# A change to a kernel

A Trainium2 kernel in raw Bass. Each change is traced through the code before it is run; then its result is given, and at the end why.

## The inputs

The reference program's inputs, by name, type and shape:

~~~text
x: float32 [3125, 64]
src: int32 [100000]
dst: int32 [100000]
edge_type_12: int32 [100000]
node_vec1: float32 [3125, 1]
L0_gnn_basis: float32 [30, 64, 64]
L0_gnn_comp: float32 [12, 30]
L0_gnn_root: float32 [64, 64]
L0_gnn_bias: float32 [64]
L1_gnn_W_unite: float32 [128, 64]
L1_gnn_b_unite: float32 [64]
L1_gnn_g1: float32 [64]
L1_gnn_be1: float32 [64]
L1_gnn_W_gconv: float32 [128, 64]
L1_gnn_b_gconv: float32 [64]
L1_gnn_g2: float32 [64]
L1_gnn_be2: float32 [64]
L1_gnn_W_transfer: float32 [128, 64]
L1_gnn_b_transfer: float32 [64]
L1_gnn_W_lin: float32 [64, 64]
L1_gnn_b_lin: float32 [64]
L1_gnn_g3: float32 [64]
L1_gnn_be3: float32 [64]
L2_gnn_W1_out: float32 [64, 64]
L2_gnn_W1_back: float32 [64, 64]
L2_gnn_W2_out: float32 [64, 64]
L2_gnn_W2_back: float32 [64, 64]
L3_gnn_w1: float32 [128, 64]
L3_gnn_b1: float32 [128]
L3_gnn_w2: float32 [64, 128]
L3_gnn_b2: float32 [64]
~~~

## The kernel

This version passes the check below. Parts that the changes do not touch are left out, as marked.

~~~python
from contextlib import ExitStack
import concourse.bass as bass
from concourse import mybir
N = 3125
D = 64
E = 100000
R = 12
BASES = 30
P = 128
NB = (N + P - 1) // P
NP = NB * P
ET = 128
IT = 782
IC = 784
REST = E - (IT - 1) * ET
GT = 17
# ... lines 17 to 22 stand in the diff
RC = 7
NROW = 832
MR = NROW // 4
MA = MR
AT = 6
TILES = 1407
REST_A = list(range(MA, (TILES + AT - 1) // AT))
MT = NT // 4
LEAD = 52
LAG = 17
FETCH = LAG - 3
AHEAD = 2
STEPS_D = (MT + LAG + 3) // 4 * 4
TRASH = 8
# ... lines 37 to 39 left out
HALF = [(0, 3 * BANK), (3 * BANK, NP - 3 * BANK)]
# ... lines 41 to 51 left out
ALL = E + N
# ... lines 53 to 61 left out
STEPS = {
    "vector": (
        "zerob", "key", "rowtot", "bins", "based", "lookups", "tab_c", "fields", "tiles", "inv", "words", "consts2",
# ... lines 65 to 115 left out
    last = MR // 4
# ... lines 117 to 132 left out
    def take(self, parts, cols, dt=f32):
        words = cols if dt in (f32, i32) else (cols + 1) // 2
        ap = self.tensor[0:parts, self.at:self.at + words]
        self.at += words
        assert self.at <= self.tensor.shape[1], (self.at, self.tensor.shape)
        return ap if dt == f32 else ap.bitcast(dt)
    def reset(self):
        self.at = 0
def build(nc, A, out, stage):
    ctx = ExitStack()
    with ctx:
# ... lines 144 to 148 left out
        def S(name):
            if name not in named:
                named[name] = ctx.enter_context(nc.semaphore(name))
            return named[name]
# ... lines 153 to 160 left out
        def after(eng, name):
            for e, names in STEPS.items():
                if name in names:
                    eng.wait_ge(S(e + "_steps"), names.index(name) + 1)
                    return
            eng.wait_ge(S(name), 1)
        slots = dram("slots", [RC * P * P, 4], i32)
        keyrow_d = dram("keyrow_d", [IC, ET], f16)
        dbrow_d = dram("dbrow_d", [IC, ET], bf16)
# ... lines 170 to 172 left out
        dlrow_d = dram("dlrow_d", [RC * P, P], bf16)
# ... lines 174 to 183 left out
        F = sb("F", [P, 6 * NP + 960])
        WK = sb("WK", [P, 5 * HALF[1][1]])
# ... lines 186 to 192 left out
        pcol = sb("pcol", [P, 1])
# ... lines 194 to 197 left out
        dlr = sb("dlr", [P, RC * P])
        srci = sb("srci", [P, RC * P], i32)
# ... lines 200 to 214 left out
        cols = sb("cols", [D, 32])
        m64 = sb("m64", [D, 4 * D])
        m512 = sb("m512", [D, 8 * D])
        gram_x = sb("gram_x", [D, D])
        wc2p = sb("wc2p", [P, 3, 3 * D], bf16)
        epsc = sb("epsc", [P, 1])
        xs = sb("xs", [P, PB, 2 * D])
        xb = sb("xb", [P, PB, 3 * D], bf16)
        rest = sb("rest", [P, PB, D])
        large = sb("large", [P, 1])
        flag = sb("flag", [1, 1], i32)
        scale = sb("scale", [P, D])
        ps = ctx.enter_context(nc.psum_tensor("ps", [P, 8, BANK], f32))
# ... lines 228 to 240 stand in the diff
        rank = sm.take(ET, GT)
        idx = sm.take(ET, 2 * GT, i32).rearrange("p (b n) -> p b n", b=2)
        rec = sm.take(ET, 2 * GT * 4, i32).rearrange("p (b n k) -> p b n k", b=2, k=4)
        junk2 = rw.take(ET, 2 * ET).rearrange("p (b e) -> p b e", b=2)
        ohL = rw.take(ET, 2 * 5 * P, f16).rearrange("p (b k n) -> p b k n", b=2, k=5)
        ohC = rw.take(ET, 2 * 5 * NB * R, f16).rearrange("p (b k n) -> p b k n", b=2, k=5)
        dloc_i = sm.take(ET, GT, i32)
        dloc = sm.take(ET, GT)
        ckey = sm.take(ET, GT)
        kk = sm.take(ET, GT)
        zk = sm.take(ET, GT)
        tot = sm.take(NB, 3 * NB).rearrange("p (k s) -> p k s", k=3)
        toti = sm.take(NB, NB, i32)
        toti2 = sm.take(NB, NB, i32)
        lasti = sm.take(NB, NB, i32)
        lasti2 = sm.take(NB, NB, i32)
        nt_f = sm.take(NB, NB)
        incl = sm.take(NB, NB)
# ... lines 259 to 264 stand in the diff
        binjunk = WK[:, 3 * BINS:4 * BINS]
        delta = WK[:, 4 * BINS:7 * BINS].rearrange("p (k s) -> p k s", k=3)
        tcol = sm.take(P, 2 * TC)
        pair_at = sm.take(P, 4)
        kcol = sm.take(P, 2 * TC)
        seen = sm.take(P, 3 * TC).rearrange("p (k c) -> p k c", k=3)
        tmp24 = sm.take(P, NB)
        dbc = sm.take(P, TC)
        sbc = sm.take(P, TC)
        dbp = sm.take(P, 4)
        fin = sm.take(P, TC)
        tr8 = sm.take(P, TC)
        rowf = sm.take(P, TC)
        rowi = sm.take(P, TC, i32)
# ... lines 279 to 287 left out
        wt_tmp = [WK[0:1, k * MT:(k + 1) * MT] for k in range(3)]
        fill = F[:, 0:RC * P * 4].bitcast(i32)
        posA = F[0:ET, RC * P * 4:RC * P * 4 + 2 * IC].bitcast(i32).rearrange("p (k n) -> p k n", k=2)
        iota_f = F[:, 19000:19000 + NB * R]
        trec = F[:, NP:NP + TC * P * 4].bitcast(i32)
        rrec = F[:, 8832:8832 + RC * P * 4].bitcast(i32)
        frow = F[:, 12416:12416 + 4 * RC * P].rearrange("p (k n) -> p k n", k=4)
        rowst = F[:, 16000:16000 + RC * P // 2].bitcast(bf16).rearrange("p (c e) -> p c e", e=P)
        ystg = F[:, 16448:16448 + 2 * R * D].rearrange("p (b n) -> p b n", b=2)
        l_y = F[:, 17984:17984 + 4 * H * D].rearrange("p (b k n) -> p b k n", b=4, k=H)
        slt, dlt, mask_a, mask_b = (WK[:, 2500 + k * NT:2500 + (k + 1) * NT] for k in range(4))
        tyr, yidx = NR[:, 0:RC * P], NR[:, RC * P:2 * RC * P].bitcast(i32)
        dlm, same = NR[:, 2 * RC * P:2 * RC * P + NT], NR[:, 2 * RC * P + NT:2 * RC * P + 2 * NT]
        keyst = WK[0:IC // 8, 0:8 * ET // 2 + 4].bitcast(f16)[:, 0:8 * ET].rearrange("r (c e) -> r c e", c=8)
        dbst = WK[0:IC // 8, 1024:1024 + 8 * ET // 2 + 4].bitcast(bf16)[:, 0:8 * ET].rearrange("r (c e) -> r c e", c=8)
        rows8 = IC // 8
        basis = WK[0:BASES, 2000:2000 + D * D]
        compT = WK[0:BASES, 6100:6100 + R]
        Wsb = RW[0:R, 0:D * D]
        Wall = RW[0:D, 0:R * D].rearrange("p (r o) -> p r o", r=R)
        ring = Region(WK)
# ... lines 309 to 335 left out
        e_g = F[:, NP:NP + 4 * HP // 2].bitcast(bf16).rearrange("p (b k n) -> p b k n", b=4, k=H)
        pgr = F[:, 6 * NP:6 * NP + 3 * H * D].rearrange("p (b k d) -> p b k d", b=3, d=D)
        a_in = [F[:, NP + at:NP + at + w] for at, w in HALF]
        a_t = [F[:, 2 * NP + at:2 * NP + at + w] for at, w in HALF]
# ... lines 340 to 345 left out
        def part_at(k, j):
            at = (2 * H + k) * D if j == 2 else (2 * k + j) * D
            return slice(at, at + D)
        arow = WK[:].rearrange("p (b n) -> p b n", b=5)
        arow_top = WK[:].bitcast(bf16).rearrange("p (b n two) -> p b n two", b=5, two=2)[:, :, :, 1]
        FT = [F[0:D, k * NP:(k + 1) * NP] for k in range(6)]
        h128 = F[:, 2 * NP:3 * NP]
# ... lines 353 to 358 left out
        FH = [F[:, k * NP:(k + 1) * NP] for k in range(6)]
        nrow, trow = RW[:, 0:NP], RW[:, NP:2 * NP]
        psN = ps[:, 0:4, :].rearrange("p b n -> p (b n)")[:, 0:NB * D]
        Qp = F[:, 3 * NP:3 * NP + NB * 3 * D // 2].bitcast(bf16)
        Rp = Qp
        rest_N = F[:, 5 * NP:5 * NP + NB * D]
        w_parts = F[0:D, 5 * NP:5 * NP + D]
# ... lines 366 to 371 left out
        PAD = slice(N, NP)
        HS = [slice(at, at + w) for at, w in HALF]
        VS = [slice(0, 3 * BANK), slice(3 * BANK, N)]
# ... lines 375 to 383 left out
        def load(eng, row, at, size, most):
            return nc.values_load_multi_w_load_instructions(
                row[:, bass.ds(at, size)], engines=[eng.engine], min_val=0, max_val=most,
# ... lines 387 to 401 left out
        def tile_row(n):
            return g_d[:, bass.ds(n * 3 * D, P * HP)].rearrange("o (p c) -> (o p) c", c=HP)[:, 0:3 * D]
        def block_at(flat, at):
            return flat[:, bass.ds(at * P, ASIZE)].rearrange("o (p c) -> (o p) c", c=NP)[:, 0:P]
# ... lines 406 to 421 left out
        def _(pool):
            def link(ins):
                links[0] += 1
                ins.then_inc(S("pool_link"), 1)
                pool.wait_ge(S("pool_link"), links[0])
            links = [0]
            nc.gpsimd.iota(iota[:], pattern=[[1, P]], base=0, channel_multiplier=0,
                           allow_small_or_imprecise_dtypes=True).then_inc(S("const"), 1)
            nc.gpsimd.iota(pcol[:], pattern=[[0, 1]], base=0, channel_multiplier=1,
                           allow_small_or_imprecise_dtypes=True).then_inc(S("const"), 1)
            nc.gpsimd.iota(tcol[:, 0:TC], pattern=[[P, TC]], base=0, channel_multiplier=1,
                           allow_small_or_imprecise_dtypes=True).then_inc(S("const"), 1)
            nc.gpsimd.iota(pair_at[:], pattern=[[P, 4]], base=0, channel_multiplier=1,
                           allow_small_or_imprecise_dtypes=True).then_inc(S("const"), 1)
            nc.gpsimd.iota(iota_f, pattern=[[1, NB * R]], base=0, channel_multiplier=0,
                           allow_small_or_imprecise_dtypes=True).then_inc(S("const"), 1)
            nc.gpsimd.iota(edge25[:], pattern=[[NB, NB]], base=0, channel_multiplier=0,
# ... lines 439 to 444 stand in the diff
            nc.gpsimd.affine_select(out=triT[:], in_=ones[:], compare_op=ALU.is_gt, fill=0.0, base=0,
                                    pattern=[[1, P]], channel_multiplier=-1).then_inc(S("tri"), 1)
            nc.gpsimd.affine_select(out=ident[:], in_=ones[:], compare_op=ALU.is_equal, fill=0.0, base=0,
                                    pattern=[[-1, P]], channel_multiplier=1).then_inc(S("ident"), 1)
            pool.wait_ge(S("filled"), 16)
            after(pool, "gate")
            def scatter(g, b, edges):
                pool.wait_ge(S("idx_ready"), g + 1)
                pool.wait_ge(S("gate"), g + 1)
                nc.gpsimd.tensor_tensor(gate[0:1, 0:1], gate[0:1, 1:2], gate[0:1, 2:3],
                                        ALU.add).then_inc(S("gate"), 1)
                for k in range(GT):
                    lanes = edges if k == GT - 1 else ET
                    nc.gpsimd.indirect_dma_start(
                        out=slots, out_offset=bass.IndirectOffsetOnAxis(ap=idx[0:lanes, b, k:k + 1], axis=0),
                        in_=rec[0:lanes, b, k, :], in_offset=None).then_inc(S(f"scattered{b}"), 16)
            with pool.Fori(0, IG // 2 - 1) as i:
                for b in range(2):
                    scatter(i * 2 + b, b, ET)
            scatter(IG - 2, 0, ET)
            scatter(IG - 1, 1, REST)
# ... lines 466 to 472 left out
            for b in range(2):
                pool.wait_ge(S(f"scattered{b}"), IG // 2 * 16 * GT)
# ... lines 475 to 478 left out
            for c in range(TC):
                nc.gpsimd.indirect_dma_start(
                    out=trec[:, c * P * 4:(c + 1) * P * 4], out_offset=None, in_=whole,
                    in_offset=bass.IndirectOffsetOnAxis(ap=rowi[:, c:c + 1], axis=0)).then_inc(S("trec_in"), 16)
# ... lines 483 to 486 left out
            for n in range(MR):
                wait_count(pool, S("l0_ys"), n - 3)
                passed_gate()
                for k in range(H):
                    nc.gpsimd.indirect_dma_start(
                        out=l_y[:, n % 4, k, :], out_offset=None, in_=table,
                        in_offset=bass.IndirectOffsetOnAxis(ap=yidx[:, n * H + k:n * H + k + 1], axis=0)).then_inc(S(f"l0_y{n % 4}"), 16)
            pool.wait_ge(S("p_out"), 16)
            for n in range(MR):
                wait_count(pool, S(f"pg_out{n % 3}"), n // 3 * 16)
                passed_gate()
                for k in range(H):
                    nc.gpsimd.indirect_dma_start(
                        out=pgr[:, n % 3, k, :], out_offset=None, in_=p_d,
                        in_offset=bass.IndirectOffsetOnAxis(ap=srci[:, n * H + k:n * H + k + 1], axis=0)).then_inc(S(f"pg_in{n % 3}"), 16)
            def low_part(i, b):
                v, v4, _ = stage_of(i, b, 3, MR)
                if v is not None:
# ... lines 505 to 508 left out
                    nc.gpsimd.dma_start(g_d[:, bass.ds(v * P * HP, P * HP)].rearrange("o (p c) -> (o p) c", c=HP),
# ... lines 510 to 512 left out
        def _(sp):
# ... lines 514 to 517 left out
            sp.dma_start(typ_c, A["typ_c"]).then_inc(S("ids"), 16)
            for ap, name in ((wts[0:D], "weights"), (wts[D:P], "weights_u"), (prm[:], "params"), (w1T[0:D], "w1T"), (w1T[D:P], "w1T"), (w2T[:], "w2T"), (b1c[:], "b1")):
                sp.dma_start(ap, A[name]).then_inc(S("wts_in"), 16)
            after(sp, "fill_set")
            sp.dma_start(slots.rearrange("(p t) k -> p (t k)", p=P), fill).then_inc(S("filled"), 16)
            sp.wait_ge(S("W_sb"), 2)
            sp.dma_start(w_d, Wsb).then_inc(S("W_out"), 16)
            sp.wait_ge(S("rows_t"), 2 * 8)
            rows = IC // 8
            sp.dma_start(keyrow_d.rearrange("(c r) e -> r c e", r=rows), keyst).then_inc(S("rows_out"), 16)
            sp.dma_start(dbrow_d.rearrange("(c r) e -> r c e", r=rows), dbst).then_inc(S("rows_out"), 16)
            sp.wait_ge(S("W_out"), 16)
            sp.wait_ge(S("rows_out"), 32)
            kd = keyrow_d.rearrange("t e -> (t e)").rearrange("(o n) -> o n", o=1)
# ... lines 532 to 543 stand in the diff
            after(sp, "lookups")
            sp.dma_start(WK[:, 0:3 * BINS], bins_d.rearrange("k s -> (k s)").rearrange("(o n) -> o n", o=1).to_broadcast([P, 3 * BINS])).then_inc(S("binrow"), 16)
            with nc.allow_non_contiguous_dma(reason="rows of one relation"):
                sp.dma_start(Wall, w_d.rearrange("r (i o) -> i r o", i=D)).then_inc(S("W_in"), 16)
            sp.dma_start(FT[0][:, 0:N], A["xT"]).then_inc(S("xT_in"), 16)
            for k in range(NB):
                sp.wait_ge(S("y_a"), k + 1)
                sp.dma_start(y_d[k * P:(k + 1) * P, :], ystg[:, k % 2, :]).then_inc(S(f"y_out{k % 2}"), 16)
            for b in range(2):
                sp.wait_ge(S(f"scattered{b}"), IG // 2 * 16 * GT)
            sp.dma_start(rrec.rearrange("p (c n) -> p c n", c=RC), slots.rearrange("(c p l) k -> p c (l k)", p=P, l=P)).then_inc(S("rrec_in"), 16)
            after(sp, "tab_c")
            with nc.allow_non_contiguous_dma(reason="one small table"):
                sp.dma_start(tab_d[0:3, :].rearrange("k (c p) -> p k c", p=P), tabc).then_inc(S("tab_out"), 16)
# ... lines 558 to 562 left out
            sp.dma_start(same, same_d.to_broadcast([P, NT])).then_inc(S("tab_in"), 16)
# ... lines 564 to 569 left out
            def put(i, b):
                n, _, _ = stage_of(i, b, 0, MR)
                if n is not None:
                    wait_count(sp, S("l0_tr"), n - 1)
                    sp.dma_start(l_row[:, b % 2, :], drows[:, bass.ds(n * HE, HE)].to_broadcast([P, HE])).then_inc(S(f"l0_row{b % 2}"), 16)
# ... lines 575 to 581 left out
            def pg_store(s, slot, count):
                sp.wait_ge(S(f"pg_in{slot}"), count * 64)
                sp.dma_start(pg_d[bass.ds(s * P, P), :], pgr[:, slot].rearrange("p k d -> p (k d)")).then_inc(S(f"pg_out{slot}"), 16)
            def product_rows(q, adj):
                def rounds(i):
                    for j in range(2 * PB):
# ... lines 588 to 591 left out
                        sp.dma_start(arow[:, j % 5, 0:w], adj[bass.ds((i * PB + j // 2) * P, P), at:at + w]).then_inc(S(f"arow{j % 5}"), 16)
# ... lines 593 to 604 left out
            def rows_b(i, b, h, r):
# ... lines 606 to 615 left out
                if half is not None:
                    first, count = blocks_in(half, b)
                    wait_count(sp, S("t_mm"), (i - 2) * 4 + b + 1)
                    piece = slice(first * P, (first + count) * P)
                    at = HALF[half][0] + first * P
                    sp.dma_start(a_in[half][:, piece], A_sd[bass.ds(row * P, P), at:at + count * P]).then_inc(S(f"t_in{half}"), 16)
                if n is not None:
                    wait_count(sp, S("b_tr"), n - 3)
                    wait_count(sp, S("b_m"), n - 3)
                    sp.dma_start(e_drow[:, b, :], drows[:, bass.ds(n * HE, HE)].to_broadcast([P, HE])).then_inc(S(f"e_row{b}"), 16)
                    sp.dma_start(e_pg[:, b, :], pg_d[bass.ds(n * P, P), :]).then_inc(S(f"e_row{b}"), 16)
                half, row = unit_of(h, r, 2 if b else 3)
                if half is not None:
                    first, count = blocks_in(half, (b - 1) % 4)
                    wait_count(sp, S("t_cp"), (i - 2) * 4 + b)
                    piece = slice(first * P, (first + count) * P)
                    at = HALF[half][0] + first * P
                    sp.dma_start(A_ds[at:at + count * P, bass.ds(row * P, P)].rearrange("(k p) c -> p k c", p=P),
                                 a_t[half][:, piece].rearrange("p (k c) -> p k c", c=P)).then_inc(S(f"t_out{half}"), 16)
            def rows_d(i, b, rows):
                n, _, _ = stage_of(i, b, 0, MR)
                if rows and n is not None:
                    wait_count(sp, S("d_tr"), n - 3)
                    sp.dma_start(e_drow[:, b, :], drows[:, bass.ds(n * HE, HE)].to_broadcast([P, HE])).then_inc(S(f"e_row{b}"), 16)
                    wait_count(sp, S("d_T"), n - 3)
                    sp.dma_start(e_in[:, b, :], h_d[bass.ds(n * P, P), :]).then_inc(S(f"d_in{b}"), 16)
# ... lines 642 to 677 left out
            full = N // P
            on = NT_[1].rearrange("p (b d) -> p b d", d=D)
            sp.dma_start(out[0:full * P, :].rearrange("(b p) d -> p b d", p=P), on[:, 0:full, :]).then_inc(S("out"), 16)
            sp.dma_start(out[full * P:N, :], on[0:N - full * P, full, :]).then_inc(S("out"), 16)
            sp.wait_ge(S("out"), 32)
        @block.vector
        def _(dve):
            links = [0]
            def link(ins):
                links[0] += 1
                ins.then_inc(S("dve_link"), 1)
                dve.wait_ge(S("dve_link"), links[0])
            def mark(ins, name):
                ins.then_inc(*now(name))
                after(dve, name)
# ... lines 693 to 705 left out
            mark(V.scalar_tensor_tensor(out=key, in0=dbf, scalar=32.0, in1=sbf, op0=ALU.mult, op1=ALU.add), "key")
# ... lines 707 to 710 left out
            def onehots(b, g):
                gs = bass.ds(g * GT, GT)
                V.tensor_tensor(ohD[:, b], dbf[:, gs].unsqueeze(2).to_broadcast([ET, GT, NB]),
                                iota[0:ET, 0:NB].unsqueeze(1).to_broadcast([ET, GT, NB]), ALU.is_equal)
                return V.tensor_tensor(ohS[:, b], sbf[:, gs].unsqueeze(2).to_broadcast([ET, GT, NB]),
                                       iota[0:ET, 0:NB].unsqueeze(1).to_broadcast([ET, GT, NB]), ALU.is_equal)
            for b in range(2):
                onehots(b, b).then_inc(S("oh"), 1)
            with dve.Fori(1, IG // 2) as i:
                for b in range(2):
                    g = i * 2 + b
                    dve.wait_ge(S("counted"), g - 1)
                    onehots(b, g).then_inc(S("oh"), 1)
# ... lines 724 to 735 stand in the diff
            link(V.tensor_copy(toti, S_v))
            link(V.tensor_single_scalar(toti2, toti, 7, op=ALU.arith_shift_right))
            link(V.tensor_scalar(nt_f, count_v, 1.0, None, ALU.max))
            link(V.tensor_tensor(nt_f, nt_f, S_v, ALU.add))
            link(V.tensor_scalar(lasti, nt_f, -1.0, None, ALU.add))
            link(V.tensor_single_scalar(lasti2, lasti, 7, op=ALU.arith_shift_right))
            link(V.tensor_tensor(nt_f, lasti2, toti2, ALU.subtract))
            link(V.tensor_scalar(nt_f, nt_f, 1.0, None, ALU.add))
            link(V.tensor_scalar(toti[:, 0:1], incl[:, NB - 1:NB], float(2 * P - 1), None, ALU.add))
            link(V.tensor_single_scalar(toti2[:, 0:1], toti[:, 0:1], 8, op=ALU.arith_shift_right))
            link(V.tensor_scalar(rt2[:, 0:1], toti2[:, 0:1], 2.0, 2.0, ALU.mult, ALU.max))
            link(V.tensor_tensor_scan(incl, nt_f, one25, 0.0, ALU.add, ALU.add))
            mark(V.tensor_copy(rt2[:, 1:2], incl[:, NB - 1:NB]), "rowtot")
            after(dve, "roff")
            link(V.tensor_copy(roff, ps[0:NB, 4, 0:2]))
            link(V.tensor_tensor(T_v, incl, nt_f, ALU.subtract))
            link(V.tensor_scalar(T_v, T_v, roff[:, 1:2], None, ALU.add))
# ... lines 753 to 759 stand in the diff
                V.tensor_single_scalar(dloc_i, dst_c[:, gs], P - 1, op=ALU.bitwise_and).then_inc(S("c_key"), 1)
                V.scalar_tensor_tensor(out=ckey, in0=dbf[:, gs], scalar=float(R), in1=typ_c[:, gs], op0=ALU.mult, op1=ALU.add)
                dve.wait_ge(S("c_key"), g * 2 + 1)
                V.tensor_copy(dloc, dloc_i).then_inc(S("c_key"), 1)
                dve.wait_ge(S("c_key"), g * 2 + 2)
                for q, (at, count) in enumerate(QUADS):
                    wait_count(dve, S("c_mm"), g * 4 + q - 1)
                    for k in range(count):
                        V.tensor_scalar(ohL[:, q % 2, k], iotah[0:ET, 0:P], dloc[:, at + k:at + k + 1], None, ALU.is_equal)
                    for k in range(count):
                        last = V.tensor_scalar(ohC[:, q % 2, k], iotah[0:ET, :], ckey[:, at + k:at + k + 1], None, ALU.is_equal)
                    last.then_inc(S("c_oh"), 1)
            dve.wait_ge(S("tri"), 2)
            def lookup(b, g, first):
                gs = bass.ds(g * GT, GT)
                q = (g - b) // 2 if isinstance(g, int) else None
                n = g + 1
# ... lines 777 to 783 stand in the diff
                dve.wait_ge(S("kk"), n)
                for k in range(GT):
                    if k >= 2:
                        dve.wait_ge(S("ranked"), g * GT + k - 1)
                    V.scalar_tensor_tensor(out=junk2[:, k % 2, :], in0=krow[:, b, k * ET:(k + 1) * ET], scalar=kk[:, k:k + 1],
                                           in1=tri[0:ET, 0:ET], op0=ALU.is_equal, op1=ALU.mult,
                                           accum_out=rank[:, k:k + 1]).then_inc(S("ranked"), 1)
                dve.wait_ge(S("ranked"), g * GT + GT)
                dve.wait_ge(S("looked"), n)
                V.tensor_tensor(sel3, ps[0:ET, 5 + b, 0:GT * NB].rearrange("p (t s) -> p t s", s=NB), ohS[:, b], ALU.mult).then_inc(S("selected"), 1)
                dve.wait_ge(S("selected"), n)
                V.tensor_reduce(base_e, sel3, AX.X, ALU.add).then_inc(S("reduced"), 1)
                if not first:
                    type_onehots(b, g)
                    dve.wait_ge(S(f"scattered{b}"), half(g, b) * (16 * GT))
# ... lines 799 to 801 left out
                V.scalar_tensor_tensor(out=rec[:, b, :, 0], in0=src_c[:, gs], scalar=float(R), in1=typ_c[:, gs], op0=ALU.mult, op1=ALU.add)
# ... lines 803 to 819 left out
            link(V.tensor_scalar(pair_at, pair_at, float(2 * P), None, ALU.mult))
# ... lines 821 to 838 left out
            link(V.scalar_tensor_tensor(out=sbc, in0=dbc, scalar=-float(NB), in1=kcol[:, 0:TC], op0=ALU.mult, op1=ALU.add))
            link(V.tensor_tensor(samec, first_tile, tile_no, ALU.is_lt))
            link(V.tensor_scalar(tmp24[:, 0:TC], tile_no, float(LAST), None, ALU.is_equal))
# ... lines 842 to 847 left out
            for k, edge in enumerate((start_v, end_v)):
                link(V.scalar_tensor_tensor(out=lane[:, k], in0=rowf, scalar=-float(P), in1=edge, op0=ALU.mult, op1=ALU.add))
            link(V.tensor_scalar(rowf, rowf, float(NROW - 1), None, ALU.min))
# ... lines 851 to 853 left out
            link(V.scalar_tensor_tensor(out=tabc[:, 1], in0=rowj[:, 0], scalar=float(P * H), in1=rowj[:, 1], op0=ALU.mult, op1=ALU.add))
            link(V.tensor_copy(tri8, tile_no))
            link(V.tensor_single_scalar(tri8b, tri8, TRASH - 1, op=ALU.bitwise_and))
            link(V.tensor_scalar(tr8, tri8b, float(NB), None, ALU.add))
# ... lines 858 to 861 left out
            mark(V.scalar_tensor_tensor(out=tabc[:, 0], in0=tmp24[:, 0:TC], scalar=float(NP), in1=dbc, op0=ALU.mult, op1=ALU.add), "tab_c")
# ... lines 863 to 865 left out
            link(V.tensor_scalar(frow[:, 1], rr_f[:, :, 1], 0.0, float(N + 1), ALU.is_lt, ALU.mult))
# ... lines 867 to 870 left out
            for k, o in enumerate((yidx, srci[:], dlr[:], tyr)):
                dve.wait_ge(S("ftr"), k + 1)
                ins = V.tensor_copy(o, ps[:, 2 * (k % 2):2 * (k % 2) + 2, :].rearrange("p b n -> p (b n)")[:, 0:RC * P])
# ... lines 874 to 885 left out
            for k, (o, op) in enumerate(((mask_a, ALU.is_ge), (mask_b, ALU.is_lt))):
                link(V.tensor_tensor(by_tile(o), iota[:].unsqueeze(1).to_broadcast([P, TC, P]),
                                     lane[:, k].unsqueeze(2).to_broadcast([P, TC, P]), op))
# ... lines 889 to 909 left out
            low, high = (WK[0:1, (3 + k) * MT:(4 + k) * MT].bitcast(i32) for k in range(2))
# ... lines 911 to 915 left out
            link(V.tensor_scalar(high[:, 0:MR], wt_tmp[0][:, 0:MR], float(2 ** 20), None, ALU.mult))
# ... lines 917 to 926 left out
            def onehots(o, grid, column, at, count):
                for k in range(count):
                    last = V.tensor_scalar(o[:, k * P:(k + 1) * P], grid, column[:, bass.ds(at + k, 1)], None, ALU.is_equal)
                return last
            def build(i, b):
# ... lines 932 to 947 left out
                def hot(o, column, k):
                    if n is not None:
                        last = V.tensor_scalar(o[:, b % 2, k * P:(k + 1) * P], iotab[:], column[:, bass.ds(n * AT + k, 1)], None, ALU.is_equal)
# ... lines 951 to 960 left out
                if x is not None:
                    dve.wait_ge(S(f"l0_row{b % 2}"), (2 * i + b // 2 + 1) * 16)
                    wait_count(dve, S("l0_g"), x - 1)
                    V.tensor_scalar(l_oDT[:, b % 2, :], l_row[:, b % 2, :], pcol[:], None, ALU.is_equal).then_inc(S("l0_tr"), 1)
                running(3)
                if y is not None:
# ... lines 967 to 969 left out
                    V.tensor_tensor(l_g, ps[:, 6 + y4 % 2, 0:H * 3 * R].rearrange("p (k j r) -> p k j r", k=H, j=3),
                                    l_oT[:, y4 % 2].unsqueeze(2).to_broadcast([P, H, 3, R]), ALU.mult).then_inc(S("l0_sel"), 1)
# ... lines 972 to 981 left out
                if x is not None:
                    wait_count(dve, S("l0_sel"), x - 1)
                    V.tensor_tensor(l_oT[:, b % 2], tyr[:, bass.ds(x * H, H)].unsqueeze(2).to_broadcast([P, H, R]),
                                    iota[:, 0:R].unsqueeze(1).to_broadcast([P, H, R]), ALU.is_equal).then_inc(S("l0_oT"), 1)
                    wait_count(dve, S("l0_sc"), x - 3)
                    onehots(l_oD[:, x4, :], iota[:], dlr, x * H, H).then_inc(S("l0_o"), 1)
                if n is not None:
                    wait_count(dve, S("bl_acc"), n * AT if not isinstance(n, int) or n else 0)
                    V.tensor_scalar(b_same[:, b % 2, :], same[:, bass.ds(n * AT, AT)], 0.0, None, ALU.add).then_inc(S("bl_same"), 1)
# ... lines 991 to 993 left out
            def rest_of_A():
                for n in REST_A + [REST_A[-1] + 1]:
# ... lines 996 to 999 left out
                    for k in range(AT):
                        for j in range(2 * k, min(2 * k + 2, 2 * size)):
                            o, column = (b_oS, slm[:, MA * AT:]) if j < size else (b_oD, dlm2)
                            last = V.tensor_scalar(o[:, n % 2, j % size * P:(j % size + 1) * P], iotab[:],
                                                   column[:, first + j % size:first + j % size + 1], None, ALU.is_equal)
# ... lines 1005 to 1015 left out
            vl = slice(0, N)
            def col(k):
                return cols[:, k:k + 1]
            def ln(tag, o, t):
                def blocks(ap):
                    return ap.rearrange("p (b d) -> p b d", d=D)
                def spread(k):
                    return stat[:, k, :].unsqueeze(2).to_broadcast([P, NB, D])
# ... lines 1024 to 1035 left out
                for end, bs in zip(AB, (slice(0, 12), slice(12, NB))):
# ... lines 1037 to 1062 left out
            def summed(source, o, src, bias):
                for k, (end, v) in enumerate(zip(AB, VS)):
                    if source:
                        after(dve, source + end)
                    link(V.scalar_tensor_tensor(out=o[:, v], in0=src[:, v], scalar=bias, in1=zc.to_broadcast([D, v.stop - v.start]),
                                                op0=ALU.add, op1=ALU.max, accum_out=col(11 + k)))
            def bn(tag, X, o, g, be, relu):
                link(V.tensor_tensor(col(0), col(11), col(12), ALU.add))
                link(V.tensor_scalar(col(0), col(0), 1.0 / N, None, ALU.mult))
                link(V.scalar_tensor_tensor(out=o[:, vl], in0=X[:, vl], scalar=col(0), in1=X[:, vl], op0=ALU.subtract, op1=ALU.mult,
                                            accum_out=col(1)))
                affine(tag, col(0), col(1), g, be, col(3), col(4), 1.0 / N)
# ... lines 1075 to 1089 left out
            def split(q, src):
                def rounds(i):
                    for j in range(PB):
                        x = src[:, bass.ds((i * PB + j) * D, D)]
# ... lines 1094 to 1114 left out
            link(V.tensor_copy(NT_[0].rearrange("p (b d) -> p b d", d=D), sm25.unsqueeze(2).to_broadcast([P, NB, D])))
# ... lines 1116 to 1142 left out
            mark(V.tensor_copy(NT_[1].rearrange("p (b d) -> p b d", d=D), odeg[:].unsqueeze(2).to_broadcast([P, NB, D])), "odeg_rep")
# ... lines 1144 to 1173 left out
            def round_b(i, b, h, r):
                n, n4, n_i = stage_of(i, b, 0, MR)
                if n is not None:
                    dve.wait_ge(S(f"e_row{b}"), (n_i + 1) * 32)
                    wait_count(dve, S("b_z"), n - 1)
                    V.tensor_scalar(e_oDT[:, b % 2, :], e_drow[:, b, :], pcol[:], None, ALU.is_equal).then_inc(S("b_tr"), 1)
# ... lines 1180 to 1186 left out
                if n is not None:
                    wait_count(dve, S("b_s"), n - 1)
                    V.tensor_tensor(four(e_m[:, b % 2, :]), four(e_pg[:, b, :]), scale[:].unsqueeze(1).to_broadcast([P, H, D]),
# ... lines 1190 to 1207 left out
            def round_d(i, b, rows):
                n, n4, n_i = stage_of(i, b, 0, MR)
                if rows and n is not None:
                    dve.wait_ge(S(f"e_row{b}"), (n_i + 1) * 16 + ROW_B)
                    wait_count(dve, S("d_z"), n - 1)
                    V.tensor_scalar(e_oDT[:, b % 2, :], e_drow[:, b, :], pcol[:], None, ALU.is_equal).then_inc(S("d_tr"), 1)
# ... lines 1214 to 1312 left out
            for end, h in zip(AB, HS):
                mark(V.tensor_copy(FH[1][:, h], psH[:, h]), "m3" + end)
            for end, h in zip(AB, HS):
                after(dve, "h128_ps" + end)
                mark(V.tensor_scalar(h128[:, h], psH[:, h], b1c[:], 0.0, ALU.add, ALU.max), "h128" + end)
            link(halves("up_ps", lambda h: V.tensor_scalar(FT[3][:, h], psF[:, h], pr["L3_gnn_b2"], 0.0, ALU.add, ALU.max)))
            mark(V.scalar_tensor_tensor(out=FT[5], in0=FT[0], scalar=2.0, in1=FT[3], op0=ALU.mult, op1=ALU.add), "ln3_in")
            ln("ln3", NT_[1], NT_[2])
        @block.scalar
        def _(act):
            after(act, "W_ps")
            for k in range(2):
                nc.scalar.activation(Wsb[:, k * 4 * BANK:(k + 1) * 4 * BANK], ps[0:R, 4 * k:4 * k + 4, :].rearrange("p b n -> p (b n)"),
# ... lines 1326 to 1345 stand in the diff
                    act.wait_ge(S(f"y_out{k % 2}"), 16 * (k // 2))
                nc.scalar.activation(ystg[:, k % 2, :].rearrange("p (h n) -> p h n", h=2), ps[:, 2 * (k % 2):2 * (k % 2) + 2, 0:R * D // 2],
                                     ACT.Copy).then_inc(S("y_a"), 1)
            act.wait_ge(S("tab_in"), 48)
            after(act, "consts2")
            def put(i, b):
                u, _, _ = stage_of(i, b, 1, MA)
                if u is not None:
                    at = load(act, tab, u * AT + 4, AT - 4, A_ROWS * NB - NP + NB - 1)
                    for k in range(4, AT):
                        act.wait_ge(S("bl_acc"), u * AT + k + 1)
                        act.dma_start(block_at(A_sd_d, at[k - 4]), b_acc[:, k, :]).then_inc(S(f"bl_out{k}"), 16)
                n, s4, i4 = stage_of(i, b, 1, MR)
                if n is not None:
# ... lines 1360 to 1362 left out
                    for k in range(H):
                        last = nc.scalar.activation(l_ys[:, s4 % 2, k, :], l_y[:, s4, k, :], ACT.Copy, scale=l_w[:, s4 % 2, k:k + 1])
# ... lines 1365 to 1369 left out
            def to_sb(name, o, in_):
                after(act, name + "_ps")
                nc.scalar.activation(o, in_, ACT.Copy).then_inc(*now(name))
            def stationary(q, src):
                def rounds(i):
                    for j in range(PB):
                        wait_count(act, S("pr_mm"), i * 2 * PB + q * PH + 2 * (j - PB + 1))
                        nc.scalar.activation(xs[:, j, 0:D], src[:, bass.ds((i * PB + j) * D, D)], ACT.Copy).then_inc(S("pr_xs"), 1)
# ... lines 1378 to 1380 left out
            def upper(q, o):
                act.wait_ge(S("pr_mm"), (q + 1) * PH)
                nc.scalar.activation(o, psU, ACT.Copy).then_inc(S("upper"), 1)
# ... lines 1384 to 1405 left out
            nc.scalar.activation(scale[:], ps[:, 6, 0:D], ACT.Copy).then_inc(*now("scale"))
# ... lines 1407 to 1417 left out
            def middle_part(p, v, v4):
                act.wait_ge(S(p + "_r"), v + 1)
                nc.scalar.activation(part(p, v4, 1), four(e_r[:, v4 % 2, :]), ACT.Copy).then_inc(S(p + "_mid"), 1)
            def round_b(i, b, h, r):
# ... lines 1422 to 1428 left out
                if half is not None:
# ... lines 1430 to 1432 left out
                    nc.scalar.activation(a_t[half][:, first * P:(first + count) * P], ps[:, 6, 0:count * P], ACT.Copy).then_inc(S("t_cp"), 1)
                w, w4, _ = stage_of(i, b, 4, MR)
                if w is not None:
                    act.wait_ge(S("b_lo"), w + 1)
                    act.dma_start(h_d[bass.ds(w * P, P), :], e_hp[:, w4, :]).then_inc(S(f"e_out{w4}"), 16)
            turn_steps(act, round_b, MR + 4)
            after(act, "accb")
            nc.scalar.activation(gram_u, ps[D:P, 7, :], ACT.Copy).then_inc(*now("gram_up"))
# ... lines 1441 to 1446 left out
            def round_d(i, b, rows):
# ... lines 1448 to 1451 left out
                if u is not None:
                    act.wait_ge(S("d_z"), u + 1)
                    wait_count(act, S("d_s"), u - 1)
                    nc.scalar.activation(z_view(e_c[:, u4 % 2]), z_of(0), ACT.Copy).then_inc(S("d_c"), 1)
                n, s4, _ = stage_of(i, b, 0, MR)
                if n is not None:
                    act.wait_ge(S("d_T"), n + 1)
                    wait_count(act, S("d_z"), n - 1)
                    nc.scalar.activation(e_hT[:, s4 % 2, :], ps[:, 6 + s4 % 2, 0:HP // 2].bitcast(bf16), ACT.Copy).then_inc(S("d_hT"), 1)
# ... lines 1461 to 1469 left out
            act.dma_start(nrow[:, 0:N], norm_d[:, 0:N].to_broadcast([P, N])).then_inc(S("rows_in"), 16)
            act.dma_start(trow[:, 0:N], A["normt"].to_broadcast([P, N])).then_inc(S("rows_in"), 16)
# ... lines 1472 to 1483 left out
        def _(pe):
# ... lines 1485 to 1493 left out
            last.then_inc(S("W_ps"), 1)
            after(pe, "ident")
            after(pe, "key")
            pe.wait_ge(S("W_sb"), 2)
            for n, col in enumerate((key, dbf)):
                for c in range(8):
                    m = n * 8 + c
                    if m >= 2:
                        pe.wait_ge(S("rows_t"), m - 1)
                    nc.tensor.transpose(ps[0:rows8, c % 2, 0:ET], col[:, c * rows8:(c + 1) * rows8],
                                        ident[0:ET, 0:ET]).then_inc(S("row_tr"), 1)
            def count(b, g, first):
                pe.wait_ge(S("oh"), g + 1)
# ... lines 1507 to 1513 stand in the diff
            with pe.Fori(1, IG // 2) as i:
                for b in range(2):
                    count(b, i * 2 + b, False)
            after(pe, "rowtot")
            pe.wait_ge(S("tri"), 2)
            nc.tensor.matmul(ps[0:NB, 4, 0:2], triT[0:NB, 0:NB], rt2, start=True, stop=True).then_inc(S("roff"), 1)
            def look(b, g, first):
                pe.wait_ge(S("ohT"), g + 1)
                pe.wait_ge(S("cg"), g + 1)
# ... lines 1523 to 1530 stand in the diff
                    for k in range(count):
                        last = nc.tensor.matmul(ps[:, 7, 0:NB * R], ohL[:, q % 2, k], ohC[:, q % 2, k], start=False, stop=False)
                    last.then_inc(S("c_mm"), 1)
            clear(7)
            for b in range(2):
                look(b, b, True)
            with pe.Fori(1, IG // 2) as i:
                for b in range(2):
                    look(b, i * 2 + b, False)
            clear(7, True).then_inc(*now("cnt"))
            pe.wait_ge(S("W_in"), 16)
            pe.wait_ge(S("xT_in"), 16)
            after(pe, "lookups")
# ... lines 1544 to 1552 left out
            for f in range(4):
                pe.wait_ge(S("frow"), f + 1)
                wait_count(pe, S("fcp"), f - 1)
                for c in range(RC):
# ... lines 1557 to 1569 left out
            def build(i, b):
                n, _, _ = stage_of(i, b, 0, MA)
                if n is not None:
                    pe.wait_ge(S("bl_oh"), n + 1)
                    for k in range(AT):
                        if k % 4 == 0:
                            wait_count(pe, S("bl_acc"), n * AT - AT + min(k + 4, AT) if not isinstance(n, int) or n else 0)
                        e = slice(k * P, (k + 1) * P)
# ... lines 1578 to 1581 left out
                if x is not None:
# ... lines 1583 to 1585 left out
                    for k in range(H):
                        at = k * 3 * R
                        last = nc.tensor.matmul(ps[:, 6 + b % 2, at:at + 3 * R], l_oDT[:, b % 2, k * P:(k + 1) * P],
                                                invp[:, bass.ds(dbs[k // 2] * 3 * R, 3 * R)], start=True, stop=True)
                    last.then_inc(S("l0_g"), 1)
                y, y4, _ = stage_of(i, b, 2, MR)
                if y is not None:
# ... lines 1593 to 1595 left out
                    for k in range(H):
                        last = nc.tensor.matmul(psN[:, bass.ds(dbs[k // 2] * D, D)], l_oD[:, y4, k * P:(k + 1) * P],
# ... lines 1598 to 1600 left out
            def rest_of_A():
                for n in REST_A:
                    pe.wait_ge(S("bl_oh"), n + 1)
                    size = in_group(n)
                    for k in range(size):
                        if k % 4 == 0:
                            pe.wait_ge(S("bl_acc"), n * AT - AT + min(k + 4, AT))
                        e = slice(k * P, (k + 1) * P)
# ... lines 1609 to 1726 left out
            def round_b(i, b, h, r):
                x, x4, _ = stage_of(i, b, 4, MR)
                if x is not None:
# ... lines 1730 to 1732 left out
                    for k in range(H):
                        for j in range(3):
                            nc.tensor.matmul(psN[:, bass.ds(dbs[k // 2] * D, D)], e_o[:, x4, k * P:(k + 1) * P], e_hp[:, x4, part_at(k, j)],
# ... lines 1736 to 1744 left out
                if n is not None:
# ... lines 1746 to 1748 left out
                    for k in range(H):
                        for j in range(3):
                            last = nc.tensor.matmul(ps[:, 4 + b % 2, k * D:(k + 1) * D], e_oDT[:, b % 2, k * P:(k + 1) * P],
                                                    Qp[:, bass.ds(dbs[k // 2] * 3 * D + j * D, D)], start=j == 0, stop=j == 2)
# ... lines 1753 to 1792 left out
            def round_d(i, b, rows):
# ... lines 1794 to 1806 left out
                if m is not None:
                    pe.wait_ge(S("d_o"), m + 1)
                    pe.wait_ge(S(f"bl_out{m4}"), (mi + 1) * 64 + OUT_A[m4])
                    for k in range(H):
                        sb = block_of(held[0][b], k)
                        for j in range(3):
                            last = nc.tensor.matmul(psN[:, bass.ds(sb * D, D)], e_o[:, m4, k * P:(k + 1) * P], e_g[:, m4, k, j * D:(j + 1) * D],
# ... lines 1814 to 1816 left out
                if rows and u is not None:
# ... lines 1818 to 1821 left out
                    for k in range(H):
                        e = slice(k * P, (k + 1) * P)
# ... lines 1824 to 1826 left out
                        last = nc.tensor.matmul(o, e_oDT[:, u4 % 2, e], Rp[:, bass.ds(dbs[k // 2] * 3 * D, 3 * D)], start=False, stop=True)
# ... lines 1828 to 1847 left out
def kernel(**inputs):
# ... lines 1849 to 1852 left out
    def columns(v, empty):
        return np.ascontiguousarray(np.concatenate([v, np.full(IC * ET - E, empty, v.dtype)]).reshape(IC, ET).T)
# ... lines 1855 to 1864 left out
    arrays.update({
# ... lines 1866 to 1870 left out
        "basis": a["L0_gnn_basis"].reshape(BASES, D * D), "normt": a["node_vec1"].reshape(1, N),
# ... lines 1872 to 1875 left out
    out = nc.dram_tensor("out", (N, D), f32, kind="ExternalOutput").ap()
# ... lines 1877 to 1879 left out
~~~

## The check

Each version is built for the chip and then run in the instruction-level simulator with its race detector on. The run must end, and the outputs must be finite and agree with the reference within bounds. A version can fail by a data race, a semaphore race, a deadlock, NaN or inf, wrong values, a read of memory that it has not written, or a refusal by the build. The simulator fills memory that was never written with NaN and refuses most reads of bytes that still belong to an earlier tile.

## Change 1, to the kernel above

~~~diff
--- before.py
+++ after.py
@@ -17,6 +17,9 @@
 QUADS = ((0, 4), (4, 4), (8, 4), (12, 5))
 IG = IT // GT
 GE = GT * ET
+IH = IT // 2
+UP = 64
+BOTH = UP + (N + P - 1) // P
 BINS = NB * NB
 NT = 1408
 TC = NT // P
@@ -228,13 +231,14 @@
         rn, rr, rw = Region(NR), Region(RW), Region(WK)
         src_c, dst_c, typ_c = (rn.take(ET, IC, i32) for _ in range(3))
         dbf, sbf, key = (rn.take(ET, IC) for _ in range(3))
-        C = F[0:NB, 0:(IT + 1) * NB].rearrange("p (t s) -> p t s", s=NB)
+        C = F[0:BOTH, 0:(IH + 1) * NB].rearrange("p (t s) -> p t s", s=NB)
+        at_half = [slice(UP * b, UP * b + NB) for b in range(2)]
         krow = rr.take(ET, 2 * GE, f16).rearrange("p (b n) -> p b n", b=2)
-        drow = rr.take(NB, 2 * GE, bf16).rearrange("p (b n) -> p b n", b=2)
+        drow = rr.take(BOTH, 2 * GE, bf16).rearrange("p (b n) -> p b n", b=2)
         ohS = rr.take(ET, 2 * GT * NB, bf16).rearrange("p (b t s) -> p b t s", b=2, s=NB)
         ohD = rr.take(ET, 2 * GT * NB, bf16).rearrange("p (b t s) -> p b t s", b=2, s=NB)
-        ohT = rw.take(NB, 2 * GE).rearrange("p (b n) -> p b n", b=2)
-        cg = rw.take(NB, 2 * GT * NB).rearrange("p (b n) -> p b n", b=2)
+        ohT = rw.take(BOTH, 2 * GE).rearrange("p (b n) -> p b n", b=2)
+        cg = rw.take(BOTH, 2 * GT * NB).rearrange("p (b n) -> p b n", b=2)
         sm = Region(small)
         sel3 = sm.take(ET, GT * NB).rearrange("p (t s) -> p t s", s=NB)
         base_e = sm.take(ET, GT)
@@ -259,6 +263,10 @@
         one25 = sm.take(NB, NB)
         roff = sm.take(NB, 2)
         rt2 = sm.take(NB, 2)
+        first_n = sm.take(NB, NB)
+        count_v = sm.take(NB, NB)
+        start_n = sm.take(BOTH, NB)
+        pcol_up = sm.take(BOTH, 1)
         tri8 = sm.take(P, TC, i32)
         tri8b = sm.take(P, TC, i32)
         bins3 = WK[:, 0:3 * BINS].rearrange("p (k s) -> p k s", k=3)
@@ -439,6 +447,7 @@
                            allow_small_or_imprecise_dtypes=True).then_inc(S("const"), 1)
             nc.gpsimd.memset(ones[:], 1.0).then_inc(S("ones"), 1)
             nc.gpsimd.memset(gate[:], 0.0).then_inc(S("gate"), 1)
+            nc.gpsimd.memset(F[0:BOTH, RC * P * 4 + 2 * IC:(IH + 1) * NB], 0.0).then_inc(S("C_set"), 1)
             after(pool, "ones")
             nc.gpsimd.affine_select(out=tri[:], in_=ones[:], compare_op=ALU.is_gt, fill=0.0, base=0,
                                     pattern=[[-1, P]], channel_multiplier=1).then_inc(S("tri"), 1)
@@ -532,12 +541,12 @@
             dd = dbrow_d.rearrange("t e -> (t e)").rearrange("(o n) -> o n", o=1)
             for b in range(2):
                 sp.dma_start(krow[:, b, :], kd[:, b * GE:(b + 1) * GE].to_broadcast([ET, GE])).then_inc(S(f"krow{b}"), 16)
-                sp.dma_start(drow[:, b, :], dd[:, b * GE:(b + 1) * GE].to_broadcast([NB, GE])).then_inc(S(f"krow{b}"), 16)
+                sp.dma_start(drow[at_half[b], b, :], dd[:, b * GE:(b + 1) * GE].to_broadcast([NB, GE])).then_inc(S(f"krow{b}"), 16)
             with sp.Fori(1, IG // 2) as i:
                 for b in range(2):
                     sp.wait_ge(S("idx_ready"), i * 2 + b - 1)
                     sp.dma_start(krow[:, b, :], kd[:, bass.ds((i * 2 + b) * GE, GE)].to_broadcast([ET, GE])).then_inc(S(f"krow{b}"), 16)
-                    sp.dma_start(drow[:, b, :], dd[:, bass.ds((i * 2 + b) * GE, GE)].to_broadcast([NB, GE])).then_inc(S(f"krow{b}"), 16)
+                    sp.dma_start(drow[at_half[b], b, :], dd[:, bass.ds((i * 2 + b) * GE, GE)].to_broadcast([NB, GE])).then_inc(S(f"krow{b}"), 16)
             after(sp, "bins")
             sp.dma_start(bins_d.rearrange("k (p s) -> p k s", s=NB), tot).then_inc(S("bins_out"), 16)
             sp.wait_ge(S("bins_out"), 16)
@@ -724,12 +733,14 @@
             dve.wait_ge(S("C_in"), IG)
             dve.wait_ge(S("filled"), 16)
             link(V.memset(C[:, 0, :], 0.0))
-            zero = WK[0:NB, 2000:2000 + IT]
+            zero = WK[0:BOTH, 2000:2000 + IH]
             link(V.memset(zero, 0.0))
             for s in range(NB):
-                last = V.tensor_tensor_scan(C[:, 1:IT + 1, s], C[:, 1:IT + 1, s], zero, 0.0, ALU.add, ALU.add)
+                last = V.tensor_tensor_scan(C[:, 1:IH + 1, s], C[:, 1:IH + 1, s], zero, 0.0, ALU.add, ALU.add)
                 link(last)
-            count_v, T_v, S_v, E_v = C[:, IT, :], tot[:, 0], tot[:, 1], tot[:, 2]
+            T_v, S_v, E_v = tot[:, 0], tot[:, 1], tot[:, 2]
+            link(V.tensor_copy(first_n, C[at_half[1], IH, :]))
+            link(V.tensor_tensor(count_v, C[at_half[0], IH, :], first_n, ALU.add))
             link(V.memset(one25, 0.0))
             link(V.tensor_tensor_scan(incl, count_v, one25, 0.0, ALU.add, ALU.add))
             link(V.tensor_tensor(S_v, incl, count_v, ALU.subtract))
@@ -753,7 +764,12 @@
             link(V.tensor_scalar(roff[:, 0:1], roff[:, 0:1], float(P), None, ALU.mult))
             link(V.tensor_scalar(S_v, S_v, roff[:, 0:1], None, ALU.add))
             mark(V.tensor_tensor(E_v, S_v, count_v, ALU.add), "bins")
-            mark(V.tensor_tensor(C[:, 0:IT, :], C[:, 0:IT, :], S_v.unsqueeze(1).to_broadcast([NB, IT, NB]), ALU.add), "based")
+            link(V.memset(start_n, 0.0))
+            link(V.tensor_copy(start_n[at_half[0]], S_v))
+            link(V.tensor_tensor(first_n, C[at_half[0], IH, :], S_v, ALU.add))
+            link(V.tensor_copy(start_n[at_half[1]], first_n))
+            link(V.tensor_scalar(pcol_up, pcol[0:BOTH], float(-UP), None, ALU.add))
+            mark(V.tensor_tensor(C[:, 0:IH, :], C[:, 0:IH, :], start_n.unsqueeze(1).to_broadcast([BOTH, IH, NB]), ALU.add), "based")
             def type_onehots(b, g):
                 gs = bass.ds(g * GT, GT)
                 wait_count(dve, S("c_oh"), g * 4)
@@ -777,7 +793,7 @@
                 dve.wait_ge(S(f"krow{b}"), (half(g, b) + 1) * 32)
                 if not first:
                     dve.wait_ge(S("looked"), g - 1)
-                V.tensor_scalar(ohT[:, b, :], drow[:, b, :], pcol[0:NB, :], None, ALU.is_equal).then_inc(S("ohT"), 1)
+                V.tensor_scalar(ohT[at_half[b], b, :], drow[at_half[b], b, :], (pcol, pcol_up)[b][at_half[b], :], None, ALU.is_equal).then_inc(S("ohT"), 1)
                 V.tensor_tensor(ohS[:, b], sbf[:, gs].unsqueeze(2).to_broadcast([ET, GT, NB]),
                                 iota[0:ET, 0:NB].unsqueeze(1).to_broadcast([ET, GT, NB]), ALU.is_equal)
                 V.tensor_tensor(kk, key[:, gs], zk, ALU.add).then_inc(S("kk"), 1)
@@ -1326,20 +1342,21 @@
                                      ACT.Copy).then_inc(S("W_sb"), 1)
             act.wait_ge(S("filled"), 16)
             after(act, "key")
+            act.wait_ge(S("C_set"), 1)
             with act.Fori(0, IG // 2) as i:
                 for b in range(2):
                     g = i * 2 + b
                     act.wait_ge(S("counted"), g + 1)
-                    nc.scalar.activation(C[:, bass.ds(g * GT + 1, GT), :], ps[0:NB, 2 + b, 0:GT * NB].rearrange("p (t s) -> p t s", s=NB),
+                    nc.scalar.activation(C[at_half[b], bass.ds(i * GT + 1, GT), :], ps[at_half[b], 2 + b, 0:GT * NB].rearrange("p (t s) -> p t s", s=NB),
                                          ACT.Copy).then_inc(S("C_in"), 1)
             after(act, "based")
             for b in range(2):
-                nc.scalar.activation(cg[:, b, :].rearrange("p (t s) -> p t s", s=NB), C[:, b * GT:(b + 1) * GT, :], ACT.Copy).then_inc(S("cg"), 1)
+                nc.scalar.activation(cg[at_half[b], b, :].rearrange("p (t s) -> p t s", s=NB), C[at_half[b], 0:GT, :], ACT.Copy).then_inc(S("cg"), 1)
             with act.Fori(1, IG // 2) as i:
                 for b in range(2):
                     g = i * 2 + b
                     act.wait_ge(S("looked"), g - 1)
-                    nc.scalar.activation(cg[:, b, :].rearrange("p (t s) -> p t s", s=NB), C[:, bass.ds(g * GT, GT), :], ACT.Copy).then_inc(S("cg"), 1)
+                    nc.scalar.activation(cg[at_half[b], b, :].rearrange("p (t s) -> p t s", s=NB), C[at_half[b], bass.ds(i * GT, GT), :], ACT.Copy).then_inc(S("cg"), 1)
             for k in range(NB):
                 act.wait_ge(S("y_ps"), k + 1)
                 if k >= 2:
@@ -1507,7 +1524,7 @@
                 if not first:
                     pe.wait_ge(S("C_in"), g - 1)
                 for k in range(GT):
-                    last = nc.tensor.matmul(ps[0:NB, 2 + b, k * NB:(k + 1) * NB], ohD[:, b, k, :], ohS[:, b, k, :], start=True, stop=True)
+                    last = nc.tensor.matmul(ps[at_half[b], 2 + b, k * NB:(k + 1) * NB], ohD[:, b, k, :], ohS[:, b, k, :], start=True, stop=True)
                 last.then_inc(S("counted"), 1)
             for b in range(2):
                 count(b, b, True)
@@ -1523,8 +1540,8 @@
                 if not first:
                     pe.wait_ge(S("selected"), g - 1)
                 for k in range(GT):
-                    last = nc.tensor.matmul(ps[0:ET, 5 + b, k * NB:(k + 1) * NB], ohT[:, b, k * ET:(k + 1) * ET],
-                                            cg[:, b, k * NB:(k + 1) * NB], start=True, stop=True)
+                    last = nc.tensor.matmul(ps[0:ET, 5 + b, k * NB:(k + 1) * NB], ohT[at_half[b], b, k * ET:(k + 1) * ET],
+                                            cg[at_half[b], b, k * NB:(k + 1) * NB], start=True, stop=True)
                 last.then_inc(S("looked"), 1)
                 for q, (_, count) in enumerate(QUADS):
                     pe.wait_ge(S("c_oh"), g * 4 + q + 1)
~~~

### Trace

1. Hunks in diff order.
   - Constants: IH = 391, UP = 64, BOTH = 89.
   - Views: `C` becomes F[0:89, 0:9800] (it was F[0:25, 0:19575]). `drow`, `ohT` and `cg` grow to 89 partitions with the same columns.
   - `sm` tiles: `first_n`, `count_v`, `start_n`, `pcol_up`, 76 words.
   - Pool: memset of F[0:89, 5152:9800], semaphore `C_set`.
   - SP: the `drow` loads go to `at_half[b]`.
   - DVE: memset, `zero`, scan over 391 columns, `count_v`, `start_n`, `pcol_up`, "based", `ohT`.
   - ACT: wait on `C_set`; `C` and `cg` copies by half.
   - PE: counts into ps[at_half[b], 2 + b]; lookups read `at_half[b]`.

2. Is the index arithmetic right? IG = 782 // 17 = 46, so i runs 0..22.
   - ACT writes tiles i*17+1 .. i*17+17. That is 1..17 at i = 0, 188..204 at i = 11 and 375..391 at i = 22. Index 391 is the last of IH + 1 = 392.
   - `cg` reads i*17 .. i*17+16, which ends at 390.
   - Even groups live on partitions 0..24 and odd groups on 64..88, so every tile has one place.

3. Does splitting the prefix give two edges one slot?
   - Even groups start at `S_v`.
   - Odd groups start at `first_n` = C[at_half[0], IH] + S_v, the end of the even groups' range.
   - `count_v` is the sum of both totals, so `E_v` is unchanged. "based" changes only C[:, 0:IH], and `first_n` reads column IH before it.
   - The order within a bin changes but stays one-to-one.

4. Are the operands at partition 64 legal?
   - The count matmul has M = 25 with output at partition 64, a permitted column start. The lookup has K = 25 with both operands at 64, a permitted row start.
   - The Trainium skill warns that different row tiles may not write one PSUM bank together. Here b = 0 writes bank 5 and b = 1 writes bank 6 (`5 + b`), so they are apart.
   - ACT reads ps[64:89] and writes C[64:89].
   - DVE copies 64..88 to 0..24 and back with one tensor input each.
   - The two-input add has both inputs at partition 0.

5. Who writes `pcol_up` before `ohT` uses it? `link(V.tensor_scalar(pcol_up, pcol[0:BOTH], float(-UP), ...))` gives 0..24 on rows 64..88 and waits. For b = 1, `(pcol, pcol_up)[b][at_half[b], :]` picks those rows. `drow` rows 64..88 arrive under `krow1`, which the lookup awaits at (half + 1)*32. The numbers match.

6. Do the wider views collide with other tenants?
   - `zero` is columns 2000..2390. `keyst` ends at 516, and `dbst` stays within columns 1024..1539. `basis` shared rows 0..24 before too.
   - `drow` for b = 1 leaves the `Wsb` rows 0..11.
   - `ohT` for b = 1 uses columns 2176..4351, clear of `keyst`.
   - `iota_f` at 19000 no longer overlaps `C`.

7. Is the Pool memset ordered? ACT waits for `C_set` before its first `C` write, and DVE waits for `C_in` at IG = 46, so the memset precedes the scan. SP's read of `fill` covers columns 0..3583, outside the memset. DVE waits for `filled` at 16 before it overwrites that range. The per-group waits (`counted`, `C_in`, `looked`, `selected`) keep their values. No cycle appears.

8. What does the scan read on partitions 25..63? `V.tensor_tensor_scan(C[:, 1:IH + 1, s], C[:, 1:IH + 1, s], zero, ...)` covers all 89 partitions. ACT writes only 0..24 and 64..88. The DVE memset of C[:, 0, :] covers columns 0..24, and Pool zeroes 5152..9799. On rows 25..63, columns 25..3583 still hold `fill` and 3584..5151 hold `posA`. These bytes appear to have been written, so they need not be the simulator's first-fill NaN. Their values still need a check.

9. What are the `fill` values when read as float32?
   - `fill` is a bitcast to i32 and initialises `slots`, whose records have four int32 fields.
   - Empty slots are later recognised by `V.tensor_scalar(frow[:, 1], rr_f[:, :, 1], 0.0, float(N + 1), ALU.is_lt, ALU.mult)`. An unscattered record therefore has a negative field 1, and adding N + 1 fits the value -1.
   - Any int32 from -8388607 to -1 has the bits of a float32 NaN; -1 is 0xFFFFFFFF.
   - The lines that set `fill` and derive `rr_f` are left out, so the exact number is inferred.

10. Does the scan meet that field? It steps 25 columns at a time from 25 + s. As 25 mod 4 = 1, any four consecutive tiles touch all four record fields. Each of the 25 scans therefore meets field 1 within its first four elements on rows 25..63. The running sum is NaN from there to tile 391. In the passing code `C` had only partitions 0..24, all overwritten by ACT or, for tile 0, by the DVE memset, so `fill` was never read as float32.

11. Do the NaNs reach results? "based" adds `start_n`, zero there, and keeps them NaN. `cg`, `first_n` and the lookup matmuls read only `at_half`, and DVE lanes are independent, so the output stays clean. The check, however, also counts a NaN on the way. The scan itself produces one on unused lanes under any schedule.

12. Remaining places. The `sm` growth of 76 words meets an assert against a width not printed, so no sum can be formed. Later users of `C` past column 9800 are not visible in the printed lines.

13. Weighing. Arithmetic, ordering and tile positions close. The open fault is the scan over rows 25..63, where the added memset begins only at 5152 and leaves the integer fill below. With negative int32 fill this makes NaN in the first scan on every schedule, before any wrong output could be seen. Two uncertainties remain: the hidden value of `fill`, and whether a NaN confined to unread lanes is reported. The forecast is a NaN on the way, with a substantial chance of passing.

Verdict before the run: it produces NaN or inf (chance of passing: 42 in 100).

### Result

The version produced NaN or inf.

~~~text
NonfiniteError: F has 5577 nan elements, 16.026322595476884%
~~~

## Trying a fix

Steps 8 to 10 found this. The percentage implies 34799 = 89 * 391 elements, one scan's input at s = 0; 5577 = 39 * 143 is rows 25..63 times tiles 1..143, columns 25..3575, all inside `fill`. So likely every field, not only field 1, is negative.

~~~diff
--- before.py
+++ after.py
@@ -457,4 +457,6 @@
                                     pattern=[[-1, P]], channel_multiplier=1).then_inc(S("ident"), 1)
             pool.wait_ge(S("filled"), 16)
+            after(pool, "key")
+            nc.gpsimd.memset(F[0:BOTH, 0:RC * P * 4 + 2 * IC], 0.0).then_inc(S("C_set"), 1)
             after(pool, "gate")
             def scatter(g, b, edges):
@@ -1343,5 +1345,5 @@
             act.wait_ge(S("filled"), 16)
             after(act, "key")
-            act.wait_ge(S("C_set"), 1)
+            act.wait_ge(S("C_set"), 2)
             with act.Fori(0, IG // 2) as i:
                 for b in range(2):
~~~

The second memset zeroes columns 0..5151 after `filled` and `key`; `C_set` at 2 holds ACT's copies behind it. Rows 25..63 then scan and take `start_n` as zeros, while the live halves are overwritten. Pool needs nothing later than `key`, so no cycle appears. The remaining risks are a hidden reader of `posA` after `key`, and a second fault in later users of `F` that the NaN hid. The first is unlikely, since ACT overwrote `posA` after the same step before. Chance of passing: 77 in 100.

The patched version passed the check.

The run confirms that zeroing the rest of `C` removes the NaN; the patched version was not run on a chip. On rows 25..63 it clears lanes that no printed line reads for a result, and the live halves are overwritten afterwards, so it satisfies the check and leaves the outputs as they were. It keeps the shared scan and the early clear. Pool's later work now also waits for `key`. The forecast's "ACT overwrote `posA`" holds only for rows 0..24 of the passing kernel, so that no hidden reader needs the other rows was a guess. The run found no such race and no second fault.

## Why change 1 failed

The rule is the checker's: no operand that a VectorE instruction such as this scan reads as float may be non-finite, even on lanes that nothing reads later. It comes from the message. Before the change, `C` had 25 partitions, and ACT overwrote every tile that the scan read there, so the scan never read `fill` as float32.

On a chip the lanes are independent (Trainium skill, VectorE page), and `first_n`, `cg` and the lookups read only `at_half`, so only the checker objects. A chip was not run.

The trace in hindsight. The forecast was right, and by the real cause. Step 8 decided it, with step 9's reading of the bits.

Step 9 inferred the value, as the lines that set `fill` are left out. The result shows more: the `fill` words that the first scan reads are all NaN patterns, not field 1 alone, so step 10's search for field 1 was not needed. Step 10's running sum is not what the message counts; carried from tile 1 to 391 it would give 39 × 391 = 15249. The count fits the scan's input, not the NaN that step 11 has the scan produce.

The result settles both doubts of step 13: the fill reads as NaN, and a NaN confined to unread lanes is reported. Step 12's space sum is closed by the patched version, which keeps the same tiles and builds; its later users of `F` showed no fault either.

To carry over. When an operation is widened over a partition gap that no producer writes, list every earlier tenant of those rows over the whole column range, and read integer fill as the float dtype the widened instruction uses. A clear that starts past that tenant leaves its bits as operands.
